# A change to a kernel

A Trainium2 kernel in Tile for eight cores. Each change is traced through the code before it is run; then its result is given, and at the end why.

## The reference

~~~python
import numpy as np
import jax
import jax.numpy as jnp
def _softmax(x, axis=-1):
    return jax.nn.softmax(x, axis=axis)
def _gelu(x):
    return jax.nn.gelu(x, approximate=True)
def _silu(x):
    return jax.nn.silu(x)
def _sigmoid(x):
    return jax.nn.sigmoid(x)
def _layernorm(x, axis=-1, eps=1e-05):
    m = jnp.mean(x, axis=axis, keepdims=True)
    v = jnp.var(x, axis=axis, keepdims=True)
    return (x - m) / jnp.sqrt(v + eps)
def _scatter_add(tgt, idx, src, axis=0):
    return tgt.at[idx].add(src)
def _segment_sum(src, seg, n):
    return jax.ops.segment_sum(src, seg, n)
kernel_name = 'mk_macaron_d1_jaxref_r8_2dbc9f'
def setup_float32(seed: int=0):
    np.random.seed(seed)
    _w = jnp.asarray
    def _L0_attn_setup():
        import jax, jax.numpy as jnp
        import numpy as np
        B, S, EMB = (2, 256, 512)
        NHEADS, KVHEADS, HEAD_D = (32, 8, 128)
        SPLITS = (NHEADS * HEAD_D, KVHEADS * HEAD_D, KVHEADS * HEAD_D)
        key = jax.random.key(0)
        k1, k2, k3 = jax.random.split(key, 3)
        q = jax.random.normal(k1, (B, S, EMB), dtype=jnp.float32)
        w_qkv = jax.random.normal(k2, (sum(SPLITS), EMB), dtype=jnp.float32) * 0.02
        w_dense = jax.random.normal(k3, (EMB, NHEADS * HEAD_D), dtype=jnp.float32) * 0.02
        return {'q': q, 'w_qkv': w_qkv, 'w_dense': w_dense}
    _L0_attn_in = _L0_attn_setup()
    def _L0_ffn_setup():
        import jax, jax.numpy as jnp
        import numpy as np
        HIDDEN = 512
        MOE_INTER = 128
        SHARED_INTER = 512
        NUM_EXPERTS = 16
        TOP_K = 2
        def _moe_forward(x, gate_w, w_gate_up, w_down, shared_w_gate_up, shared_w_down):
            orig_shape = x.shape
            x2 = x.reshape(-1, orig_shape[-1])
            gu_s = x2 @ shared_w_gate_up.T
            g_s, u_s = jnp.split(gu_s, 2, axis=-1)
            shared_out = jax.nn.silu(g_s) * u_s @ shared_w_down.T
            logits = x2 @ gate_w.T
            probs = jax.nn.softmax(logits, axis=-1)
            topk_vals, topk_idx = jax.lax.top_k(probs, TOP_K)
            topk_vals = topk_vals / jnp.sum(topk_vals, axis=-1, keepdims=True)
            combine = jnp.sum(jax.nn.one_hot(topk_idx, NUM_EXPERTS, dtype=x2.dtype) * topk_vals[..., None], axis=1)
            gu = jnp.einsum('th,eih->eti', x2, w_gate_up)
            g, u = jnp.split(gu, 2, axis=-1)
            act = jax.nn.silu(g) * u
            out_e = jnp.einsum('eti,ehi->eth', act, w_down)
            moe_out = jnp.einsum('eth,te->th', out_e, combine)
            return (moe_out + shared_out).reshape(orig_shape)
        key = jax.random.key(0)
        ks = jax.random.split(key, 6)
        s = 0.02
        hidden_states = jax.random.normal(ks[0], (2, 256, HIDDEN), dtype=jnp.float32)
        gate_w = jax.random.normal(ks[1], (NUM_EXPERTS, HIDDEN), dtype=jnp.float32) * s
        w_gate_up = jax.random.normal(ks[2], (NUM_EXPERTS, 2 * MOE_INTER, HIDDEN), dtype=jnp.float32) * s
        w_down = jax.random.normal(ks[3], (NUM_EXPERTS, HIDDEN, MOE_INTER), dtype=jnp.float32) * s
        shared_w_gate_up = jax.random.normal(ks[4], (2 * SHARED_INTER, HIDDEN), dtype=jnp.float32) * s
        shared_w_down = jax.random.normal(ks[5], (HIDDEN, SHARED_INTER), dtype=jnp.float32) * s
        return {'hidden_states': hidden_states, 'gate_w': gate_w, 'w_gate_up': w_gate_up, 'w_down': w_down, 'shared_w_gate_up': shared_w_gate_up, 'shared_w_down': shared_w_down}
    _L0_ffn_in = _L0_ffn_setup()
    _d = {'L0_attn_q': _L0_attn_in['q'], 'L0_attn_w_qkv': _L0_attn_in['w_qkv'], 'L0_attn_w_dense': _L0_attn_in['w_dense'], 'L0_ffn_gate_w': _L0_ffn_in['gate_w'], 'L0_ffn_w_gate_up': _L0_ffn_in['w_gate_up'], 'L0_ffn_w_down': _L0_ffn_in['w_down'], 'L0_ffn_shared_w_gate_up': _L0_ffn_in['shared_w_gate_up'], 'L0_ffn_shared_w_down': _L0_ffn_in['shared_w_down']}
    _x0 = _d['L0_attn_q']
    _d['L0_attn_q'] = jax.random.normal(jax.random.fold_in(jax.random.key(0), 1), (2, 512, 512), dtype=_x0.dtype)
    del _x0
    return _d
def reference_float32(L0_attn_q, L0_attn_w_qkv, L0_attn_w_dense, L0_ffn_gate_w, L0_ffn_w_gate_up, L0_ffn_w_down, L0_ffn_shared_w_gate_up, L0_ffn_shared_w_down):
    def _L0_attn_ref(q, w_qkv, w_dense):
        import jax, jax.numpy as jnp
        import numpy as np
        B, S, EMB = (2, 256, 512)
        NHEADS, KVHEADS, HEAD_D = (32, 8, 128)
        SPLITS = (NHEADS * HEAD_D, KVHEADS * HEAD_D, KVHEADS * HEAD_D)
        Bq, Sq, _ = q.shape
        qkv = q @ w_qkv.T
        qs, ks, vs = jnp.split(qkv, np.cumsum(SPLITS)[:-1], axis=-1)
        G = NHEADS // KVHEADS
        qh = qs.reshape(Bq, Sq, KVHEADS, G, HEAD_D)
        kh = ks.reshape(Bq, Sq, KVHEADS, HEAD_D)
        vh = vs.reshape(Bq, Sq, KVHEADS, HEAD_D)
        scale = 1.0 / jnp.sqrt(jnp.float32(HEAD_D))
        scores = jnp.einsum('bskgd,btkd->bkgst', qh, kh) * scale
        causal = jnp.tril(jnp.ones((Sq, Sq), dtype=bool))
        scores = jnp.where(causal, scores, jnp.finfo(scores.dtype).min)
        probs = jax.nn.softmax(scores, axis=-1)
        attn = jnp.einsum('bkgst,btkd->bskgd', probs, vh)
        attn = attn.reshape(Bq, Sq, NHEADS * HEAD_D)
        return attn @ w_dense.T
    def _L0_ffn_ref(hidden_states, gate_w, w_gate_up, w_down, shared_w_gate_up, shared_w_down):
        import jax, jax.numpy as jnp
        import numpy as np
        HIDDEN = 512
        MOE_INTER = 128
        SHARED_INTER = 512
        NUM_EXPERTS = 16
        TOP_K = 2
        def _moe_forward(x, gate_w, w_gate_up, w_down, shared_w_gate_up, shared_w_down):
            orig_shape = x.shape
            x2 = x.reshape(-1, orig_shape[-1])
            gu_s = x2 @ shared_w_gate_up.T
            g_s, u_s = jnp.split(gu_s, 2, axis=-1)
            shared_out = jax.nn.silu(g_s) * u_s @ shared_w_down.T
            logits = x2 @ gate_w.T
            probs = jax.nn.softmax(logits, axis=-1)
            topk_vals, topk_idx = jax.lax.top_k(probs, TOP_K)
            topk_vals = topk_vals / jnp.sum(topk_vals, axis=-1, keepdims=True)
            combine = jnp.sum(jax.nn.one_hot(topk_idx, NUM_EXPERTS, dtype=x2.dtype) * topk_vals[..., None], axis=1)
            gu = jnp.einsum('th,eih->eti', x2, w_gate_up)
            g, u = jnp.split(gu, 2, axis=-1)
            act = jax.nn.silu(g) * u
            out_e = jnp.einsum('eti,ehi->eth', act, w_down)
            moe_out = jnp.einsum('eth,te->th', out_e, combine)
            return (moe_out + shared_out).reshape(orig_shape)
        return _moe_forward(hidden_states, gate_w, w_gate_up, w_down, shared_w_gate_up, shared_w_down)
    x = L0_attn_q
    x = x + 0.5 * _L0_ffn_ref(_layernorm(x, axis=-1), L0_ffn_gate_w, L0_ffn_w_gate_up, L0_ffn_w_down, L0_ffn_shared_w_gate_up, L0_ffn_shared_w_down)
    x = x + _L0_attn_ref(_layernorm(x, axis=-1), L0_attn_w_qkv, L0_attn_w_dense)
    x = x + 0.5 * _L0_ffn_ref(_layernorm(x, axis=-1), L0_ffn_gate_w, L0_ffn_w_gate_up, L0_ffn_w_down, L0_ffn_shared_w_gate_up, L0_ffn_shared_w_down)
    return x
_drawn_inputs = setup_float32
def setup_float32(seed=0):
    import zlib
    import numpy as np
    out = dict(_drawn_inputs(seed))
    spreads = {}
    factors = {'L0_ffn_gate_w': 3.481, 'L0_ffn_w_gate_up': 3.236, 'L0_ffn_w_down': 3.238}
    for name, (base, spread) in spreads.items():
        noise = np.random.default_rng([zlib.crc32(name.encode()), seed]).standard_normal(out[name].shape)
        drawn = base * np.exp(spread * noise) if base else spread * noise
        out[name] = jnp.asarray(drawn.astype(out[name].dtype))
    for name, factor in factors.items():
        out[name] = (out[name] * factor).astype(out[name].dtype)
    return out
def setup_inputs():
    return {k: jnp.asarray(v).astype(jnp.bfloat16) for k, v in setup_float32(0).items()}
def reference(**inputs):
    out = reference_float32(**{k: v.astype(jnp.float32) for k, v in inputs.items()})
    return jax.tree.map(lambda v: v.astype(jnp.bfloat16), out)
~~~

## The kernel

This version passes the check below. Parts that the changes do not touch are left out, as marked.

~~~python
from concourse import mybir
import concourse.bass as bass
from concourse.masks import make_identity, make_causal_mask
BF = mybir.dt.bfloat16
F32 = mybir.dt.float32
AF = mybir.ActivationFunctionType
ALU = mybir.AluOpType
AX = mybir.AxisListType
EIGHT = ("core_a", "core_b", "hbm")
def input_shard_spec():
    return {
        "L0_attn_q": (None, EIGHT, None),
# ... lines 13 to 22 left out
class Scheduler:
# ... lines 24 to 33 left out
    def op(self, costs, fn, r=(), w=(), use=(), new=(), xfer=None, table=None):
        o = Op()
        o.costs, o.fn, o.reads, o.writes, o.new = costs, fn, list(r), list(w), list(new)
        o.uses = list(use) + [key for _, key in o.new]
        o.xfer, o.table, o.group = xfer, table, self.group
        o.lat = None if xfer is None else self.PRE + xfer + self.POST
        o.idx = len(self.ops)
        for tag, key in o.new:
            self.tag_of[key] = tag
        for key in o.uses:
            self.users.setdefault(key, []).append(o)
        o.preds = []
        for key in o.reads:
            o.preds += self.writer[key]
        for key in o.writes:
            self.writer.setdefault(key, []).append(o)
        for key in use:
            first = self.users[key][0]
            if first is not o:
                o.preds.append(first)
        o.preds = list({id(p): p for p in o.preds}.values())
        self.ops.append(o)
        return o
# ... lines 57 to 62 left out
    def levels(self):
        for o in self.ops:
            o.succs = []
        for o in self.ops:
            for p in o.preds:
                p.succs.append(o)
        for o in reversed(self.ops):
            best = 0.0
            if o.xfer is not None:
                o.lat = self.PRE + o.xfer + self.POST
# ... lines 73 to 79 stand in the diff
        table = None
        slot_free = {tag: [(0.0, i) for i in range(n)] for tag, n in self.slots.items()}
        slot_held = {}
        left = {key: len(u) for key, u in self.users.items()}
        waiting = [len(o.preds) for o in ops]
        ready = [o for o in ops if not o.preds]
        arrive = [0.0] * len(ops)
        order = []
        while ready:
            best = []
            for o in ready:
                t_slot = 0.0
                ok = True
                for tag, _ in o.new:
# ... lines 94 to 100 left out
                pick = None
                for eng, cost in o.costs.items():
                    t = max(free.get(eng, 0.0), t_slot)
                    for p in o.preds:
                        t = max(t, p.lat if p.xfer is not None else p.end + self.latency(p, p.eng, eng))
                    if eng == "S" and o.table and table not in o.table:
                        cost += self.TABLE
                    if pick is None or t + cost < pick[0]:
                        pick = (t + cost, t, eng)
# ... lines 110 to 112 left out
            _, o, pick = max((b for b in best if b[0] <= t0 + 0.06), key=lambda b: (prio(b[1]), -b[1].idx))
# ... lines 114 to 121 left out
            order.append(o)
            o.where = {}
            for tag, key in o.new:
                slot = min(slot_free[tag])
                slot_free[tag].remove(slot)
                slot_held[key] = [0.0, slot[1]]
                o.where[key] = slot[1]
            for key in o.uses:
                slot_held[key][0] = max(slot_held[key][0], o.end)
                left[key] -= 1
                if left[key] == 0:
                    slot_free[self.tag_of[key]].append(tuple(slot_held[key]))
            for s in o.succs:
                waiting[s.idx] -= 1
                if waiting[s.idx] == 0:
                    ready.append(s)
        assert len(order) == len(ops)
        order.sort(key=lambda o: o.start)
        return order, max(o.end for o in order)
def c_pe(*cols):
    return {"PE": sum(max(c, 64) for c in cols) / 1950.0 + 0.003 * len(cols)}
def c_v(n):
    return n / 960.0 + 0.065
def c_v2(n):
    return n / 1920.0 + 0.065
def c_s(n):
# ... lines 148 to 157 stand in the diff
class Kernel:
    def __init__(self, tc, ins, outs):
        self.tc, self.nc, self.ins, self.out = tc, tc.nc, ins, outs[0]
        self.S = Scheduler(SLOTS)
        self.T = {}
        self.n = 0
    def const(self, name, shape, dt):
        self.T[name] = self.cp.tile(shape, dt, name=name)
        return self.T[name]
    def take(self, tag, key, slot):
        shape, dt, pool = {
            "sc": ([128, 512], F32, self.ps),
            "mm": ([128, 512], F32, self.ps),
            "tp": ([128, 1024], BF, self.ps),
            "ex": ([128, 512], F32, self.ps),
            "sg": ([128, 512], F32, self.wk),
# ... lines 174 to 179 stand in the diff
    def op(self, costs, fn, r=(), w=(), use=(), new=(), xfer=None, table=None):
        def emit(o):
            for tag, key in new:
                if key not in self.T:
                    self.take(tag, key, o.where[key])
            fn(o.eng)
        return self.S.op(costs, emit, r, w, use, new, xfer, table)
    def copy(self, eng, out, in_):
        if eng == "V":
            self.nc.vector.tensor_copy(out, in_)
        elif eng == "P":
            self.nc.gpsimd.tensor_copy(out, in_)
        else:
            self.nc.scalar.copy(out, in_)
    def buffers(self):
# ... lines 195 to 247 stand in the diff
        nc, ins = self.nc, self.ins
        T = self.T
        x = ins["L0_attn_q"]
        gu = ins["L0_ffn_w_gate_up"].rearrange("e (m p) h -> p (e m) h", p=128)
        sgu = ins["L0_ffn_shared_w_gate_up"]
        wq = ins["L0_attn_w_qkv"]
        wd = ins["L0_ffn_w_down"]
        dma = nc.sync.dma_start
        self.const("x", [128, 512], BF)
        self.const("g_n", [16, 512], BF)
        self.const("gu_n", [128, 4, 512], BF)
        self.const("sgu_n", [128, 512], BF)
        self.const("dn_n", [128, 2, 4, 128], BF)
        self.const("sd_n", [128, 4, 64], BF)
        self.const("xr", [128, 2, 256], BF)
        self.const("qkv_n", [128, 6, 512], BF)
        self.const("wd_n", [128, 4, 512], BF)
# ... lines 265 to 269 left out
        self.load("g_n", lambda: dma(out=T["g_n"][:], in_=ins["L0_ffn_gate_w"][:, :]), 16384)
# ... lines 271 to 288 left out
    def attention_loads(self):
        nc, ins, T = self.nc, self.ins, self.T
# ... lines 291 to 296 left out
        self.op({"P": 0.2}, hold, r=[("X", ("ag0", 0))], w=["hold"])
        for key, lo, n in (("k", 4096, 128), ("v", 5120, 128), ("q", 0, 512)):
            m = {"q": 0, "k": 4, "v": 5}[key]
            def fn(lo=lo, n=n, m=m):
                dma(
                    out=T["qkv_n"][:, m : m + n // 128, :],
                    in_=wq[bass.ds(self.pid * n + lo, n), :].rearrange("(n p) h -> p n h", p=128),
                )
            self.load((key, "w_n"), fn, n * 1024, r=["hold"])
        self.load(
            "wd_n",
            lambda: dma(out=T["wd_n"][:], in_=ins["L0_attn_w_dense"].rearrange("(j p) c -> p j c", p=128)),
            524288,
            r=["hold"],
        )
    def identity(self):
        nc, T = self.nc, self.T
        self.const("ident", [128, 128], BF)
        self.const("mhalf", [128, 1], F32)
        def ident(eng):
            make_identity(nc, T["ident"][:])
            nc.gpsimd.memset(T["mhalf"][:], -0.5)
        self.op({"P": 0.7}, ident, w=["ident", "mhalf"])
    def constants(self):
# ... lines 321 to 327 stand in the diff
            self.const(f"act2{b}", [128, 512], BF)
# ... lines 329 to 346 stand in the diff
        def vec_consts(eng):
            nc.vector.tensor_scalar(T["identh"][:], T["ident"][:], 0.5, None, op0=ALU.mult)
            nc.vector.tensor_copy(T["identf"][:], T["ident"][:])
            pairs = lambda key: T[key][:].rearrange("p (w g) -> p w g", g=2)
# ... lines 351 to 365 stand in the diff
        fillers = []
        last = 0.0
        for i, o in enumerate(pe):
            gap = o.start - last
            if gap > 0.25 and last > 3.0:
                for q in pe[i:]:
                    if q.new and q.slot_at <= last:
                        break
                else:
                    q = None
                n = int((gap - 0.1) / 0.07)
                if q is not None:
                    fillers.append((last, q, n))
            last = o.end
        def fill(q, n):
            tag, key = q.new[0]
            if key not in T:
                self.take(tag, key, q.where[key])
            bank = T[key][:].bitcast(F32) if tag == "tp" else T[key][:]
            for _ in range(n):
                nc.tensor.matmul(bank[:, 0:128], lhsT=T["ident"][:], rhs=T["ident"][:], start=True, stop=True)
        todo = [(o.start, 1, lambda o=o: o.fn(o)) for o in order]
        todo += [(t, 0, lambda q=q, n=n: fill(q, n)) for t, q, n in fillers]
        todo.sort(key=lambda x: x[:2])
        for _, _, fn in todo:
            fn()
    def transposes(self, key, r, blocks, out, cols, cost_scale=1.0):
        nc, T = self.nc, self.T
        tp = ("tp", key)
# ... lines 395 to 398 left out
                nc.tensor.transpose(t[0:m, i * 128 : i * 128 + n], blk, T["ident"][0:n, 0:n])
        self.op(c_pe(*[128] * cols), pe, r=list(r) + ["ident"], w=[tp], new=[("tp", tp)])
        self.op(
# ... lines 402 to 405 left out
            use=[tp],
        )
    def ffn_tiles(self):
        for name, shape in (
            ("guT", [128, 4, 512]), ("sguT", [128, 4, 128]), ("dnT", [128, 2, 512]), ("sdT", [128, 512]), ("gT", [128, 4, 16]),
        ):
            self.const(name, shape, BF)
    def ffn_weights(self):
        T = self.T
        def rows(dst, src_key, src, m, key):
# ... lines 416 to 422 left out
        self.rows = rows
# ... lines 424 to 441 left out
    def attention_weights(self):
        T = self.T
        self.const("qkvT", [128, 4, 768], BF)
        self.const("wdT", [128, 4, 512], BF)
        for m in (4, 0, 5, 1, 2, 3):
            src = {4: "k", 5: "v"}.get(m, "q")
# ... lines 448 to 456 left out
    def first_norm(self):
        nc, T = self.nc, self.T
        for name, shape, dt in (
            ("st0", [128, 6], F32), ("mv0", [128, 2], F32), ("rstd0", [128, 1], F32), ("xn0", [128, 512], BF),
            ("ag0_src", [128, 2, 4, 64], BF), ("xT", [128, 4, 128], BF), ("ve0", [128, 1], F32),
        ):
# ... lines 463 to 482 left out
        tp = ("tp", "first")
# ... lines 484 to 500 left out
    def first_route(self):
        nc, T = self.nc, self.T
# ... lines 503 to 516 left out
        ex = ("ex", "first")
        def pe(eng):
            lg = T[ex]
            for kk in range(4):
                nc.tensor.matmul(lg[:, 0:16], lhsT=T["xT"][:, kk, :], rhs=T["gT"][:, kk, :], start=kk == 0, stop=kk == 3)
            for kk in range(4):
                nc.tensor.matmul(lg[:, 16:32], lhsT=T["ones"][:], rhs=T["gT"][:, kk, :], start=kk == 0, stop=kk == 3)
        self.op(c_pe(*[64] * 8), pe, r=["xT", "gT", "ones"], w=["lg0"], new=[("ex", ex)])
        for name, shape in (("gsum", [128, 16]), ("l0", [128, 16])):
            self.const(name, shape, F32)
        def logits(eng):
            nc.vector.tensor_copy(T["gsum"][:], T[ex][:, 16:32])
            self.logits("l0", 128, T[ex][:, 0:16], T["mv0"][:, 0:1], T["rstd0"][:])
# ... lines 530 to 536 stand in the diff
        out = T[dst][0:n, :]
        nc.vector.scalar_tensor_tensor(
            out=out, in0=T["gsum"][0:n, :], scalar=mean, in1=raw, op0=ALU.mult, op1=ALU.subtract, reverse1=True
        )
        nc.vector.tensor_scalar(out, out, rstd, None, op0=ALU.mult)
    def route(self, name, ex, logits, r, n):
# ... lines 543 to 549 stand in the diff
        def top(eng):
            nc.vector.max(t("m8")[0:n, :], logits())
            nc.vector.tensor_scalar(
                t("nmid")[0:n, :], t("m8")[0:n, 0:1], t("m8")[0:n, 1:2], -0.5, op0=ALU.add, op1=ALU.mult
            )
            nc.vector.tensor_scalar(t("msk")[0:n, :], logits(), t("m8")[0:n, 1:2], 0.5, op0=ALU.is_ge, op1=ALU.mult)
        self.op({"V": 0.6}, top, r=r, w=[("top", name)], use=[ex])
        self.op(
            {"S": 0.15},
            lambda eng: nc.scalar.activation(t("th")[0:n, :], logits(), AF.Tanh, bias=t("nmid")[0:n, :]),
            r=[("top", name)],
            w=[("th", name)],
# ... lines 562 to 610 stand in the diff
            if e < 2:
                self.op(
                    c_pe(*[512] * 4), lambda eng, g=g, e=e: proj(eng, g, "guT", e * 256), r=[xkey, ("guT", 2 * e)], w=[g],
                    new=[("sc", g)],
                )
                self.op(
                    c_pe(*[512] * 4), lambda eng, u=u, e=e: proj(eng, u, "guT", e * 256 + 128), r=[xkey, ("guT", 2 * e + 1), g],
# ... lines 618 to 630 stand in the diff
                self.op(
# ... lines 632 to 641 stand in the diff
                    c_pe(*[512] * 4), lambda eng, g=g: proj(eng, g, "sguT", 0), r=[xkey, "sguT"], w=[g], new=[("sc", g)]
                )
                self.op(
                    {"S": c_s(512)},
                    lambda eng, g=g, sg=sg: nc.scalar.activation(T[sg][0:64, :], T[g][0:64, :], AF.Silu),
                    r=[g], w=[sg], use=[g], new=[("sg", sg)], table=("silu",),
                )
                self.op(
                    {"V": c_v(512)},
                    lambda eng, g=g, sg=sg: nc.vector.tensor_mul(
                        *self.by_tile(s, b, T[f"act2{b}"][0:64, :], T[g][64:128, :], T[sg][0:64, :])
                    ),
                    r=[sg, ("act2", b)] + ([("ffn_done", 0, b)] if s else []), w=[a], use=[g, sg],
# ... lines 655 to 662 left out
        self.project_out(0 if s == 0 else 2, b, down, 3, acts + [("dnT", 0), ("dnT", 1), "sdT"], acts[:2])
        self.S.writer.setdefault(("ffn_done", s, b), []).extend(self.S.writer[("src", 0 if s == 0 else 2, b)])
    def project_out(self, r, b, mm, n, reads, use):
        nc, T = self.nc, self.T
        src = self.sources[r, b]
        for t in range(4):
            o = ("o", r, b, t)
            self.op(c_pe(*[512] * n), lambda eng, o=o, t=t: mm(eng, o, t), r=reads, w=[o], use=use, new=[("mm", o)])
            self.op(
                {"V": c_v(512), "S": c_s(512)},
# ... lines 673 to 719 stand in the diff
        n = f"_{r}_{b}"
        acc = lambda: T["xs" + n][:]
        self.const("xs" + n, [128, 256], F32)
# ... lines 723 to 732 stand in the diff
            ("xn", [128, 256], BF), ("hi", [128, 4, 64], BF), ("xhi", [128, 256], BF), ("xlo", [128, 256], BF),
        ):
            self.const(nm + n, shape, dt)
        t = lambda nm: T[nm + n]
        self.op({"V": 0.42}, lambda eng: nc.vector.bn_stats(t("st")[:], acc()), r=[("acc", r, b)], w=[("st", r, b)])
        def swap(eng):
            nc.tensor.matmul(T[ex][:, 256:262], lhsT=T["identf"][:], rhs=t("st")[:], start=True, stop=True)
            nc.tensor.matmul(T[ex][:, 262:268], lhsT=T["swapf"][:], rhs=t("st")[:], start=True, stop=True)
        self.op({"PE": 0.06}, swap, r=[("st", r, b), "vconst"], w=[("pr", r, b)], new=[("ex", ex)])
        def var(eng):
            nc.vector.bn_aggr(t("mv")[:], T[ex][:, 256:268])
            nc.vector.tensor_scalar(t("ve")[:], t("mv")[:, 1:2], 1e-5, None, op0=ALU.add)
        self.op({"V": 0.33}, var, r=[("pr", r, b)], w=[("ve", r, b)], use=[ex])
        self.op(
            {"P": 0.5},
# ... lines 748 to 750 left out
        self.op(
            {"V": 0.36},
            lambda eng: nc.vector.tensor_scalar(
                t("xn")[:], acc(), t("mv")[:, 0:1], t("mv")[:, 1:2], op0=ALU.subtract, op1=ALU.mult
# ... lines 755 to 757 left out
        region = lambda: T[ex][:, 384:512].bitcast(BF)
# ... lines 759 to 763 left out
        self.op(c_pe(128, 128), turn, r=[("xn", r, b)], w=[("t", r, b)], use=[ex])
# ... lines 765 to 767 left out
            {"V": 0.27}, lambda eng: nc.vector.tensor_copy(by_col(t("hi")[:]), by_row(region())), r=[("t", r, b)],
# ... lines 769 to 778 left out
            {"V": c_v(256)}, lambda eng: nc.vector.tensor_sub(t("xlo")[:], acc(), t("xhi")[:]), r=[("xhi", r, b)],
# ... lines 780 to 783 left out
    def second_route(self, b, ex, by_row, by_col):
        nc, T = self.nc, self.T
        n = f"_1_{b}"
        t = lambda nm: T[nm + n]
        tp = ("tp", "res", b)
        for nm, shape, dt in (("xp", [128, 2, 4, 64], BF), ("l", [64, 16], F32)):
            self.const(nm + n, shape, dt)
        def turn(eng):
            for x, nm in enumerate(("xhi", "xlo")):
                for c in range(2):
                    lo = x * 256 + c * 128
                    nc.tensor.transpose(T[tp][:, lo : lo + 128], t(nm)[:, c * 128 : c * 128 + 128], T["ident"][:])
        self.op(c_pe(*[128] * 4), turn, r=[("xhi", 1, b), ("xlo", 1, b)], w=[tp], new=[("tp", tp)])
        for x in range(2):
            self.op(
                {"V": c_v2(256), "S": c_s(256)},
                lambda eng, x=x: self.copy(
                    eng, by_col(t("xp")[:, x, :, :]), by_row(T[tp][:, x * 256 : x * 256 + 256])
                ),
                r=[tp], w=[("xp", b)], use=[tp],
            )
        def pe(eng):
            for i in range(8):
                nc.tensor.matmul(
                    T[ex][0:64, 272:288], lhsT=t("xp")[:, i // 4, i % 4, :], rhs=T["gT"][:, i % 4, :], start=i == 0, stop=i == 7
                )
        self.op({"PE": 0.5}, pe, r=[("xp", b), "gT"], w=[("lg", b)], use=[ex])
        self.op(
            {"PE": 0.05},
            lambda eng: nc.tensor.matmul(
                T[ex][0:64, 288:290], lhsT=T["evenf"][:], rhs=t("mv")[:], start=True, stop=True
            ),
            r=[("rstd", 1, b)], w=[("mv64", b)], use=[ex],
        )
        self.op(
            {"V": 0.4},
            lambda eng: self.logits("l" + n, 64, T[ex][0:64, 272:288], T[ex][0:64, 288:289], T[ex][0:64, 289:290]),
# ... lines 821 to 827 stand in the diff
        xa = lambda: X["ag", 0, b]
        for nm, shape in (("qkT", [128, 5, 512]), ("v", [128, 4, 128]), ("attnT", [128, 4, 512])):
            self.const(f"{nm}{b}", shape, BF)
        for nm in ("nmax", "ssum", "rsum"):
            self.const(f"{nm}{b}", [128, 4, 4, 1], F32)
        qkT, v, attnT, nmax, ssum, rsum = [T[f"{nm}{b}"] for nm in ("qkT", "v", "attnT", "nmax", "ssum", "rsum")]
        for m in (4, 0, 1, 5, 2, 3):
            o = ("qkv", b, m)
            if m == 5:
# ... lines 837 to 843 left out
                self.op(c_pe(*[128] * 16), pe, r=[xkey, ("qkvT", m)], w=[o], new=[("mm", o)])
# ... lines 845 to 866 left out
        for st in range(4):
            pT = ("pT", b, st)
            w = (st + 1) * 128
            per = 512 // w if st < 2 else 1
            for h0 in range(0, 4, per):
                heads = list(range(h0, h0 + per))
                sc, p = ("s", b, st, h0), ("p", b, st, h0)
# ... lines 874 to 882 left out
                self.op(
                    c_pe(*[w, 128] * per), scores, r=[("qkvo", b, 4), "mask"] + [("qkvo", b, h) for h in heads], w=[sc],
                    new=[("sc", sc)],
                )
                view = lambda key, w=w, per=per: T[key][:, 0 : per * w].rearrange("p (h w) -> p h w", h=per)
                self.op(
                    {"V": c_v(per * w)},
                    lambda eng, sc=sc, view=view, st=st, h0=h0, per=per: nc.vector.tensor_reduce(
# ... lines 891 to 899 left out
                for i in range(per):
                    self.op(
                        {"S": c_s(w) + 0.1}, lambda eng, i=i, exps=exps: exps(eng, i=i), r=[("max",) + sc], w=[("e",) + sc],
                        use=[sc] + ([p] if i else []), new=[("p", p)] if i == 0 else [], table=("exp",),
# ... lines 904 to 917 left out
            for h0, nh in [(0, 4)] if st < 2 else [(0, 2), (2, 2)]:
                tp = ("tp", b, st, h0)
# ... lines 920 to 930 left out
                self.op(
                    c_pe(*[128] * (nh * blk)), turn, r=[("pn", "s", b, st, g) for g in ps_], w=[tp],
                    use=[("p", b, st, g) for g in ps_], new=[("tp", tp)],
# ... lines 934 to 940 left out
                self.op(
                    {"V": c_v2(nh * blk * 128), "S": c_s(nh * blk * 128)}, back, r=[tp], w=[("pTw", b, st)],
                    use=[tp] + ([pT] if h0 else []), new=[] if h0 else [("pT", pT)],
# ... lines 944 to 963 left out
    def build(self):
# ... lines 965 to 973 left out
        for b in range(2):
            self.S.group = ("ffn0", b)
            self.ffn(0, b)
            self.after(0, b)
            self.S.group = ("attn", b)
            self.attention(b)
            self.after(1, b)
            self.S.group = ("ffn1", b)
            self.ffn(1, b)
            self.output(b)
        self.S.levels()
        order, _ = self.S.run(lambda o: o.level + BIAS.get(o.group, 0.0))
        self.keep_warm(order)
def kernel(tc, ins, outs):
    k = Kernel(tc, ins, outs)
    with (
        tc.sbuf_pool(name="const", bufs=1) as cp,
        tc.sbuf_pool(name="wk", bufs=2) as wk,
        tc.psum_pool(name="ps", bufs=2) as ps,
    ):
# ... lines 994 to 1001 stand in the diff
~~~

## The check

Each version is built for the chip and then run in the instruction-level simulator with its race detector on. The run must end, and the outputs must be finite and agree with the reference within bounds. A version can fail by a data race, a semaphore race, a deadlock, NaN or inf, wrong values, a read of memory that it has not written, or a refusal by the build. The simulator fills memory that was never written with NaN and refuses most reads of bytes that still belong to an earlier tile. Tile gives a tile its slot at its first write; tiles of one tag take their slots in the order in which the code first writes them, while other ready work may be reordered; a deadlock over slots is found when the kernel is built.

## Change 1, to the kernel above

~~~diff
--- before.py
+++ after.py
@@ -73,7 +73,7 @@
             e = min(o.costs, key=o.costs.get)
             for s in o.succs:
                 best = max(best, s.level + self.latency(o, e, min(s.costs, key=s.costs.get)))
-            o.level = best + o.costs[e]
+            o.level = best + o.costs[e] if e != "D" or o.succs == [] else 1e3 - o.idx
     def run(self, prio):
         ops = self.ops
         free = {}
@@ -148,10 +148,8 @@
     return n / 1200.0 + 0.055
 SLOTS = {
     "sc": 3, "mm": 2, "tp": 2, "ex": 1,
-    "sg": 3, "t1": 3, "act": 3, "p": 6, "pT": 3,
+    "sg": 3, "t1": 3, "act": 3, "p": 6, "pT": 3, "cb": 2,
 }
-def halves(r, b):
-    return ((0, 64), (1, 64)) if (r, b) == (2, 1) else ((0, 128),)
 BIAS = {
     ("ffn0", 0): 3.4, ("ffn0", 1): 0.0, ("attn", 0): -1.7, ("attn", 1): -7.9, ("ffn1", 0): -8.4, ("ffn1", 1): -6.9,
 }
@@ -174,6 +172,7 @@
             "t1": ([128, 512], F32, self.wk),
             "act": ([128, 512], BF, self.wk),
             "p": ([128, 512], BF, self.wk),
+            "cb": ([128, 2, 512], F32, self.wk),
             "pT": ([128, 4, 4, 128], BF, self.wk),
         }[tag]
         self.T[key] = pool.tile(shape, dt, name=f"{tag}{slot}", bufs=1)
@@ -195,53 +194,58 @@
         shapes = {}
         for b in range(2):
             shapes["ag0", b] = [128, 4, 512]
-        shapes["c0"] = [128, 2, 512]
+        shapes["c0",] = [1, 4096]
         for b in range(2):
-            shapes["c1", b] = [128, 512]
+            shapes["c1", b] = [1, 2048]
             for r in range(3):
-                for h, rows in halves(r, b):
-                    shapes["rs", r, b, h] = [rows, 8, 256] if r == 2 else [128, 256]
+                if (r, b) != (2, 1):
+                    shapes["rs", r, b] = [128, 256]
             for r in range(2):
                 shapes["ag", r, b] = [128, 4, 512]
-            for h, rows in halves(2, b):
-                shapes["ag", 2, b, h] = [rows, 8, 256]
+        shapes["ag", 2, 0] = [128, 8, 256]
+        for q in range(4):
+            shapes["part", q] = [128, 512]
         self.X = {}
         for key, shape in shapes.items():
-            name = "x_" + "_".join(str(c) for c in (key if isinstance(key, tuple) else (key,)))
-            self.X[key] = self.cp.tile(shape, BF, name=name)
-        self.slot = {key: i for i, key in enumerate(shapes)}
-        self.signal = {(r, b): len(shapes) + 2 * r + b for r in range(2) for b in range(2)}
+            self.X[key] = self.cp.tile(shape, BF, name="x_" + "_".join(map(str, key)))[:]
+        rows = self.cp.tile([128, 8, 512], BF, name="x_rows")
+        for q in range(4):
+            self.X["rows", q] = rows[q * 32 : q * 32 + 16]
+        self.slot = {key: i for i, key in enumerate(self.X)}
+        self.signal = {}
+        for r in range(3):
+            for b in range(2):
+                self.signal[r, b] = len(self.X) + len(self.signal)
         self.sources = {}
         for r in range(3):
             for b in range(2):
-                self.sources[r, b] = self.cp.tile([128, 4, 512], BF, name=f"src{r}{b}")
-        return [self.landing(key) for key in shapes]
-    def landing(self, key):
-        return self.X[key][0:32] if key == "c0" or key[0] == "c1" else self.X[key][:]
+                if r == 2:
+                    self.sources[r, b] = self.sources[0, b]
+                else:
+                    self.sources[r, b] = self.cp.tile([128, 4, 512], BF, name=f"src{r}{b}")
+        return list(self.X.values())
     def transfer(self, key):
-        if key == "c0" or key[0] == "c1":
-            return 0.18
-        return 0.728 if key in (("rs", 2, 1, 0), ("rs", 2, 1, 1), ("ag", 2, 1, 0), ("ag", 2, 1, 1)) else 1.456
+        return {"c0": 0.18, "c1": 0.09, "part": 0.364, "rows": 0.364}.get(key[0], 1.456)
     def send(self, key, src, r, dst=None, **pattern):
         def fn(eng):
-            buf = self.landing(key)
+            buf = self.X[key]
             sem = self.cc.sems[self.slot[key]]
             inc = self.cc.remote_dma_broadcast_einops(dst(buf) if dst else buf, src(), remote_sem=sem, **pattern)
             self.cc.wait_inc(sem, inc, acquire=[buf])
         self.op({"P": 0.1}, fn, r=r, w=[("X", key)], xfer=self.transfer(key))
     def send_sum(self, r, b):
-        src, dst = self.sources[r, b], self.X["rs", r, b, 0]
+        src, dst = self.sources[r, b], self.X["rs", r, b]
         def ready(eng):
             signal = self.cc.sems[self.signal[r, b]]
             inst = self.cc.remote_sem_update_broadcast(signal, release_for_reading=[src[:]])
             self.cc.wait_inc(signal, inst.ins.remote_sem_inc(), block_collective=True, acquire=[])
-            sem = self.cc.sems[self.slot["rs", r, b, 0]]
+            sem = self.cc.sems[self.slot["rs", r, b]]
             inc = self.cc.remote_dma_broadcast_einops(
-                dst[:], src[:].rearrange("p t h -> p (t h)"), remote_sem=sem, reduce="R (S p) (q f) -> S (p q) f",
+                dst, src[:].rearrange("p t h -> p (t h)"), remote_sem=sem, reduce="R (S p) (q f) -> S (p q) f",
                 sizes=dict(p=16, q=8), op=ALU.add,
             )
-            self.cc.wait_inc(sem, inc, acquire=[dst[:]], acquire_for_writing=[src[:]])
-        self.op({"P": 0.6}, ready, r=[("src", r, b)], w=[("X", ("rs", r, b, 0))], xfer=2.913)
+            self.cc.wait_inc(sem, inc, acquire=[dst], acquire_for_writing=[src[:]])
+        self.op({"P": 0.6}, ready, r=[("src", r, b)], w=[("X", ("rs", r, b))], xfer=2.913)
     def load(self, key, fn, nbytes, r=()):
         self.op({"D": nbytes / 330e3 + 0.02}, lambda eng: fn(), r=r, w=[key])
     def loads(self):
@@ -321,7 +325,7 @@
         nc, T = self.nc, self.T
         for name, shape, dt in (
             ("identh", [128, 128], BF), ("ones", [128, 128], BF), ("mask", [128, 128], BF), ("identf", [128, 128], F32),
-            ("swapf", [128, 128], F32), ("evenf", [128, 64], F32), ("sel", [128, 2, 128], BF), ("id2", [32, 16], BF),
+            ("swapf", [128, 128], F32), ("evenf", [128, 64], F32), ("zero", [128, 16], BF), ("blocks", [128, 16], BF),
         ):
             self.const(name, shape, dt)
         for b in range(2):
@@ -329,18 +333,10 @@
         def fill(key, ap, value, n, r=("ag0_src",)):
             self.op({"P": n / 1150.0 + 0.03}, lambda eng: nc.gpsimd.memset(ap(), value), r=r, w=[key])
         self.op({"V": 0.14}, lambda eng: nc.vector.memset(T["ones"][:], 1.0), w=["ones"])
-        fill("sel0", lambda: T["sel"][:], 0.0, 256)
-        zeros = []
-        for key, ap in [(("c0", b), self.X["c0"][:, b, :]) for b in range(2)] + [
-            (("c1", b), self.X["c1", b][:]) for b in range(2)
-        ]:
-            for lo, hi in ((32, 64), (64, 128)):
-                zeros.append((("cz", key), lambda ap=ap, lo=lo, hi=hi: ap[lo:hi, :]))
+        fill("zero", lambda: T["zero"][:], 0.0, 16)
         for b in range(2):
             fill(("act2", b), lambda b=b: T[f"act2{b}"][64:128, :], 0.0, 512)
         fill("sdT", lambda: T["sdT"][64:128, :], 0.0, 512)
-        for key, ap in zeros:
-            fill(key, ap, 0.0, 512)
         self.op(
             {"P": 0.4}, lambda eng: make_causal_mask(nc, T["mask"][:], mask_val=-1e30), r=["ag0_src"], w=["mask"]
         )
@@ -351,15 +347,10 @@
             for g in range(2):
                 nc.vector.tensor_copy(pairs("swapf")[:, :, g], pairs("ident")[:, :, 1 - g])
             nc.vector.tensor_copy(T["evenf"][:], pairs("ident")[:, :, 0])
-            nc.vector.tensor_add(T["id2"][:], T["ident"][0:32, 0:16], T["ident"][0:32, 16:32])
-        self.op({"V": 1.0}, vec_consts, r=["ident", "ag0_src"], w=["vconst"])
-        def sel(eng):
-            vpid = nc.vector.partition_id()
-            for e in range(2):
-                nc.vector.tensor_copy(
-                    T["sel"][0:32, e, :], T["id2"][:, bass.ds(vpid * 2 + e, 1)].to_broadcast([32, 128])
-                )
-        self.op({"V": 0.6}, sel, r=["vconst", "sel0"], w=["sel"])
+            nc.vector.tensor_reduce(
+                T["blocks"][:], T["identh"][:].rearrange("k (r p) -> k p r", p=16), axis=AX.X, op=ALU.max
+            )
+        self.op({"V": 1.1}, vec_consts, r=["ident", "ag0_src"], w=["vconst"])
     def keep_warm(self, order):
         nc, T = self.nc, self.T
         pe = [o for o in order if o.eng == "PE"]
@@ -530,7 +521,8 @@
         self.op({"V": 0.7}, logits, r=["lg0", "rstd0", "st0"], w=["logits0", "gsum"], use=[ex])
         self.route("0", ex, lambda: T["l0"][:], ["logits0"], 128)
         self.send(
-            "c0", lambda: T["cT0"][:].rearrange("p (b t) -> p b t", b=2), [("cT", "0")], repeat="R p b t -> S p b (R t)"
+            ("c0",), lambda: T["cT0"][:].bitcast(BF).rearrange("p (b t) -> p b t", b=2), [("cT", "0")],
+            rearrange="R (S e) b t -> S (b e R t)", sizes=dict(e=2), strict_dest=False,
         )
     def logits(self, dst, n, raw, mean, rstd):
         nc, T = self.nc, self.T
@@ -543,7 +535,7 @@
         nc, T = self.nc, self.T
         for nm, shape, dt in (
             ("m8", [128, 8], F32), ("nmid", [128, 1], F32), ("th", [128, 16], F32), ("msk", [128, 16], F32),
-            ("cw", [128, 16], F32), ("cc", [128, 32], BF), ("cT", [32, 128], BF),
+            ("cw", [128, 16], F32), ("cT", [16, 128], F32),
         ):
             self.const(nm + name, shape, dt)
         t = lambda nm: T[nm + name]
@@ -562,49 +554,48 @@
             use=[ex],
             table=("exp", "silu"),
         )
-        def weights(eng):
-            nc.vector.scalar_tensor_tensor(
+        self.op(
+            {"V": 0.1},
+            lambda eng: nc.vector.scalar_tensor_tensor(
                 out=t("cw")[0:n, :], in0=t("th")[0:n, :], scalar=1.0, in1=t("msk")[0:n, :], op0=ALU.add, op1=ALU.mult
-            )
-            nc.vector.tensor_copy(t("cc")[0:n, 0:16], t("cw")[0:n, :])
-            nc.vector.tensor_sub(t("cc")[0:n, 16:32], t("cw")[0:n, :], t("cc")[0:n, 0:16])
-        self.op({"V": 0.55}, weights, r=[("th", name)], w=[("cc", name)])
-        region = lambda: T[ex][0:32, 128:192].bitcast(BF)[:, 0:n]
-        self.op(
-            c_pe(128),
-            lambda eng: nc.tensor.transpose(region(), t("cc")[0:n, :], T["ident"][0:n, 0:n]),
-            r=[("cc", name)],
-            w=[("ccT", name)],
-            use=[ex],
-        )
-        self.op(
-            {"V": 0.13},
-            lambda eng: nc.vector.tensor_copy(t("cT")[:, 0:n], region()),
-            r=[("ccT", name)],
-            w=[("cT", name)],
-            use=[ex],
+            ),
+            r=[("th", name)], w=[("cw", name)],
+        )
+        region = lambda: T[ex][0:16, 128 : 128 + n]
+        self.op(
+            c_pe(256),
+            lambda eng: nc.tensor.transpose(region(), t("cw")[0:n, :], T["identf"][0:n, 0:n]),
+            r=[("cw", name), "vconst"], w=[("cwT", name)], use=[ex],
+        )
+        self.op(
+            {"V": 0.2}, lambda eng: nc.vector.tensor_copy(t("cT")[:, 0:n], region()), r=[("cwT", name)],
+            w=[("cT", name)], use=[ex],
         )
     def by_tile(self, s, b, out, *ins):
         if (s, b) != (1, 1):
             return (out, *ins)
-        order = "i (h q s p) -> i s h p q"
         return (
-            out.rearrange(order, h=2, q=2, s=8),
-            *[x.rearrange("i (s h p q) -> i s h p q", s=8, h=2, q=2) for x in ins],
+            out.rearrange("i (q s p) -> i s q p", q=4, s=8),
+            *[x.rearrange("i (s q p) -> i s q p", s=8, q=4) for x in ins],
         )
     def ffn(self, s, b):
         nc, T, X = self.nc, self.T, self.X
         if s == 0:
-            xkey, ckey = ("X", ("ag0", b)), ("X", "c0")
+            xkey, ckey = ("X", ("ag0", b)), ("X", ("c0",))
             xk = lambda kk: X["ag0", b][:, kk, :]
-            cT = lambda: X["c0"][:, b, :]
+            crow = X["c0",][:, b * 2048 : b * 2048 + 2048]
         else:
             xkey, ckey = ("X", ("ag", 1, b)), ("X", ("c1", b))
             xk = lambda kk: X["ag", 1, b][:, kk, :]
-            cT = lambda: X["c1", b][:]
-        ckeys = [ckey, ("cz", ("c0" if s == 0 else "c1", b))]
+            crow = X["c1", b]
+        cb = ("cb", s, b)
+        self.op(
+            {"P": 1.45},
+            lambda eng: nc.gpsimd.partition_broadcast(T[cb][:].rearrange("p e t -> p (e t)"), crow.bitcast(F32)),
+            r=[ckey], w=[cb], new=[("cb", cb)],
+        )
         for e in (0, 1, 2):
-            g, u, sg, t1, a, cb = [(nm, s, b, e) for nm in ("g", "u", "sg", "t1", "act", "cb")]
+            g, u, sg, t1, a = [(nm, s, b, e) for nm in ("g", "u", "sg", "t1", "act")]
             def proj(eng, key, wt, lo):
                 for kk in range(4):
                     nc.tensor.matmul(T[key][:], lhsT=T[wt][:, kk, lo : lo + 128], rhs=xk(kk), start=kk == 0, stop=kk == 3)
@@ -618,13 +609,6 @@
                     w=[u], new=[("sc", u)],
                 )
                 self.op(
-                    c_pe(512),
-                    lambda eng, cb=cb, e=e: nc.tensor.matmul(
-                        T[cb][:].bitcast(F32), lhsT=T["sel"][:, e, :], rhs=cT(), start=True, stop=True
-                    ),
-                    r=ckeys + ["sel", u], w=[cb], new=[("tp", cb)],
-                )
-                self.op(
                     {"S": c_s(512)}, lambda eng, g=g, sg=sg: nc.scalar.activation(T[sg][:], T[g][:], AF.Silu), r=[g], w=[sg],
                     use=[g], new=[("sg", sg)], table=("silu",),
                 )
@@ -632,10 +616,11 @@
                     {"V": c_v(512)}, lambda eng, u=u, sg=sg, t1=t1: nc.vector.tensor_mul(T[t1][:], T[u][:], T[sg][:]),
                     r=[u, sg], w=[t1], use=[u, sg], new=[("t1", t1)],
                 )
-                self.op(
-                    {"V": c_v(512)},
-                    lambda eng, a=a, t1=t1, cb=cb: nc.vector.tensor_mul(*self.by_tile(s, b, T[a][:], T[cb][:].bitcast(F32), T[t1][:])),
-                    r=[t1, cb], w=[a], use=[t1, cb], new=[("act", a)],
+                def weigh(eng, a=a, t1=t1, cb=cb, e=e):
+                    mul = (nc.vector if eng == "V" else nc.gpsimd).tensor_mul
+                    mul(*self.by_tile(s, b, T[a][:], T[cb][:, e, :], T[t1][:]))
+                self.op(
+                    {"V": c_v(512), "P": 1.2}, weigh, r=[t1, cb], w=[a], use=[t1, cb], new=[("act", a)],
                 )
             else:
                 self.op(
@@ -673,47 +658,61 @@
                 lambda eng, o=o, t=t: self.copy(eng, src[:, t, :], T[o][:]),
                 r=[o], w=[("src", r, b)], use=[o],
             )
-            for h, rows in halves(r, b):
-                last = 3 if rows == 128 else 2 * h + 1
-                if t == last and r < 2:
-                    self.send_sum(r, b)
-                elif t == last:
-                    self.send(
-                        ("rs", r, b, h), lambda h=h, n=rows // 32: src[:, h * n : h * n + n, :].rearrange("p t h -> p (t h)"),
-                        [("src", r, b)], rearrange="R (S p) (q f) -> S (p q) R f", sizes=dict(p=16, q=rows // 16),
-                    )
-    def residual_in(self, r, b, acc, lhsT):
-        nc, T = self.nc, self.T
-        m = f"_{r - 1}_{b}"
-        nc.tensor.matmul(acc, lhsT=lhsT, rhs=T["xhi" + m][:], start=True, stop=False)
-        nc.tensor.matmul(acc, lhsT=lhsT, rhs=T["xlo" + m][:], start=False, stop=False)
+            if (r, b) == (2, 1):
+                self.send(
+                    ("part", t), lambda t=t: src[:, t, :], [("src", r, b)], rearrange="R (S p) f -> S (R p) f",
+                    sizes=dict(p=16),
+                )
+        if (r, b) != (2, 1):
+            self.send_sum(r, b)
     def output(self, b):
         nc, T, X = self.nc, self.T, self.X
-        for h, rows in halves(2, b):
-            ex = ("ex", 2, b, h)
-            y = f"y_{b}_{h}"
-            acc = lambda ex=ex, rows=rows: T[ex][0:rows, 0:256]
-            def total(eng, h=h, rows=rows, acc=acc):
-                self.residual_in(2, b, acc(), T["ident"][:, h * rows : h * rows + rows])
-                for c in range(8):
-                    nc.tensor.matmul(
-                        acc(), lhsT=T["identh"][0:rows, 0:rows], rhs=X["rs", 2, b, h][:, c, :], start=False, stop=c == 7
-                    )
+        if b == 0:
+            y = self.const("y", [128, 256], BF)
             self.op(
-                c_pe(*[256] * 10), total, r=[("X", ("rs", 2, b, h)), ("xhi", 1, b), ("xlo", 1, b), "vconst"], w=[("acc", 2, b, h)],
-                new=[("ex", ex)],
-            )
-            self.const(y, [rows, 256], BF)
+                {"V": 0.34},
+                lambda eng: nc.vector.scalar_tensor_tensor(
+                    out=y[:], in0=X["rs", 2, 0], scalar=0.5, in1=T["xs_1_0"][:], op0=ALU.mult, op1=ALU.add
+                ),
+                r=[("X", ("rs", 2, 0)), ("acc", 1, 0)], w=["y"],
+            )
+            self.send(("ag", 2, 0), lambda: y[:], ["y"], repeat="R p f -> S p R f")
+            rows = self.out[0].rearrange("(r t) (g f) -> (t g) r f", r=8, g=2)
+            self.op({"D": 1.56}, lambda eng: nc.sync.dma_start(out=rows, in_=X["ag", 2, 0]), r=[("X", ("ag", 2, 0))])
+            return
+        for q in range(4):
+            acc = ("yq", q)
+            y = self.const(f"y{q}", [16, 512], BF)
+            def residual(eng, q=q, acc=acc):
+                out = T[acc][0:16, :]
+                nc.tensor.matmul(out, lhsT=T["zero"][:], rhs=T["guT"][:, 0, :], start=True, stop=False)
+                for g in range(2):
+                    pick = T["ident"][:, q * 32 + g : q * 32 + 32 : 2]
+                    for part in ("xhi_1_1", "xlo_1_1"):
+                        nc.tensor.matmul(out[:, g * 256 : g * 256 + 256], lhsT=pick, rhs=T[part][:], start=False, stop=False)
             self.op(
-                {"V": c_v(256), "S": c_s(256)}, lambda eng, y=y, acc=acc: self.copy(eng, T[y][:], acc()),
-                r=[("acc", 2, b, h)], w=[("y", b, h)], use=[ex],
-            )
-            self.send(("ag", 2, b, h), lambda y=y: T[y][:], [("y", b, h)], repeat="R p f -> S p R f")
-            def store(eng, h=h):
-                n = 128 // rows
-                rows_out = self.out[b].rearrange("(r h t) (g f) -> h (t g) r f", r=8, h=n, g=2)
-                nc.sync.dma_start(out=rows_out[h], in_=X["ag", 2, b, h][:])
-            self.op({"D": 0.1}, store, r=[("X", ("ag", 2, b, h))])
+                c_pe(512, *[256] * 4), residual, r=[("xhi", 1, 1), ("xlo", 1, 1), "zero", ("src", 2, 1)], w=[("yr", q)],
+                new=[("sc", acc)],
+            )
+            self.op(
+                c_pe(512),
+                lambda eng, q=q, acc=acc: nc.tensor.matmul(
+                    T[acc][0:16, :], lhsT=T["blocks"][:], rhs=X["part", q], start=False, stop=True
+                ),
+                r=[("yr", q), ("X", ("part", q)), "vconst"], w=[acc], use=[acc],
+            )
+            for eng, lo in (("V", 0), ("S", 256)):
+                self.op(
+                    {eng: c_v(256)},
+                    lambda eng, acc=acc, y=y, lo=lo: self.copy(eng, y[:, lo : lo + 256], T[acc][0:16, lo : lo + 256]),
+                    r=[acc], w=[("y", q)], use=[acc],
+                )
+            self.send(("rows", q), lambda y=y: y[:], [("y", q)], repeat="R p f -> S p R f")
+            rows = self.out[1].rearrange("(r q p) f -> q p r f", r=8, q=4)[q]
+            self.op(
+                {"D": 0.4}, lambda eng, q=q, rows=rows: nc.sync.dma_start(out=rows, in_=X["rows", q]),
+                r=[("X", ("rows", q))],
+            )
     def after(self, r, b):
         nc, T, X = self.nc, self.T, self.X
         ex = ("ex", r, b)
@@ -723,10 +722,10 @@
         def begin(eng):
             old = T["xr"][:, b, :] if r == 0 else T[f"xs_{r - 1}_{b}"][:]
             nc.vector.scalar_tensor_tensor(
-                out=acc(), in0=X["rs", r, b, 0][:], scalar=0.5 if r == 0 else 1.0, in1=old, op0=ALU.mult, op1=ALU.add
-            )
-        self.op(
-            {"V": 0.34}, begin, r=[("X", ("rs", r, b, 0)), "xr" if r == 0 else ("acc", r - 1, b)], w=[("acc", r, b)],
+                out=acc(), in0=X["rs", r, b], scalar=0.5 if r == 0 else 1.0, in1=old, op0=ALU.mult, op1=ALU.add
+            )
+        self.op(
+            {"V": 0.34}, begin, r=[("X", ("rs", r, b)), "xr" if r == 0 else ("acc", r - 1, b)], w=[("acc", r, b)],
         )
         for nm, shape, dt in (
             ("st", [128, 6], F32), ("st2", [128, 2, 6], F32), ("mv", [128, 2], F32), ("ve", [128, 1], F32),
@@ -821,7 +820,10 @@
             r=[("lg", b), ("mv64", b), "gsum"], w=[("logits", b)], use=[ex],
         )
         self.route(f"_{b}", ex, lambda: t("l")[:], [("logits", b)], 64)
-        self.send(("c1", b), lambda: T[f"cT_{b}"][:, 0:64], [("cT", f"_{b}")], repeat="R p t -> S p (R t)")
+        self.send(
+            ("c1", b), lambda: T[f"cT_{b}"][:, 0:64].bitcast(BF), [("cT", f"_{b}")], rearrange="R (S e) t -> S (e R t)",
+            sizes=dict(e=2), strict_dest=False,
+        )
     def attention(self, b):
         nc, T, X = self.nc, self.T, self.X
         xkey = ("X", ("ag", 0, b))
@@ -994,8 +996,8 @@
         k.cp, k.wk, k.ps = cp, wk, ps
         bufs = k.buffers()
         with tc.collective(
-            replica_groups=[list(range(8))], shared_outs=bufs, shared_ins=[k.sources[r, b][:] for r in range(2) for b in range(2)],
-            sems=len(bufs) + 4
+            replica_groups=[list(range(8))], shared_outs=bufs, shared_ins=[src[:] for src in k.sources.values()],
+            sems=len(bufs) + len(k.signal)
         ) as cc, tc.manual_schedule():
             k.cc = cc
             k.build()
~~~

### Trace

1. The hunks, in the diff's order.
- `levels`: loads on "D" that have successors get priority `1e3 - o.idx`.
- `SLOTS`/`take`: new tag "cb", 2 slots of [128, 2, 512] F32; `halves` goes.
- `buffers`: c0 is [1, 4096] and c1 [1, 2048]; rs(2,1) goes; "part" ×4 and "rows" ×4 appear; `sources[2, b]` becomes `sources[0, b]`; six signals.
- `send`/`send_sum`: X holds access patterns; three-part keys.
- Constants: "zero" and "blocks" replace "sel", "id2" and the memsets of c0/c1.
- `route`: fp32 weights are transposed into ex columns 128 onward; cT is [16, 128] F32.
- `by_tile`/`ffn`: `partition_broadcast` into cb replaces the select matmul; `weigh` runs on V or P.
- `project_out`/`output`: (2,0) uses a reducing sum, (2,1) four row parts.
- `after`, c1 send, `kernel`: keys, patterns, lists of shared buffers.

2. Priority. The conditional covers the whole sum: `best + o.costs[e]`, or 1e3 minus the index. Predecessors such as the hold op inherit about 1e3. Could this invert a dependence? `ready` takes only ops whose `waiting` count is zero, so only order among ready ops moves. Output stores have no successors and keep the ordinary level.

3. Combine weights, first route. cT0 is [16, 128] F32; bitcast gives 256 BF elements, split as b=2, t=128, which is 64 fp32 values per batch. "R (S e) b t -> S (b e R t)" with e=2 gives S=8 and a destination of 2·2·8·128 = 4096 elements, the shape of c0. For b=1, `crow` is elements 2048..4095; as F32 that is 1024 = 2 experts × 512 tokens, token index R·64+t. For c1: 64 F32 are 128 BF, and 2·8·128 = 2048. The row order equals `T[cb][:, e, :]`. Each core receives rows 2S and 2S+1, its own experts, in place of the former selector with `vpid * 2 + e`.

4. The transpose. Input cw is F32, `identf` is F32, and the PSUM output is F32, which meets the Trainium skill's rule that a transpose writes its input dtype. For n=128 it takes columns 128..255, for n=64 columns 128..191. Other ex regions are 0..31, 256..267, 272..289 and 384..511, so nothing overlaps. Does its start flag break an open group? The logits groups end before `th`, and `cw` depends on `th`. `identf` comes from "vconst", which the op now reads.

5. cb. Source row on partition 0 in SBUF, output 128 partitions in SBUF, on gpsimd: legal as to memory. Its writer is the remote c0/c1 transfer, acquired in `send`, and the op reads `ckey`. Both `weigh` ops use it, so the slot stays held until expert 1 is done. Can two slots lock up? Four keys exist; (1,0) comes after (0,0) has been consumed and (1,1) after (0,1), and neither early key waits on a late one. No cycle. Closures: `cb` and `crow` are bound once per `ffn` call, and `weigh` binds `a, t1, cb, e` as defaults.

6. `weigh` on gpsimd reads cb and t1, both in SBUF; no PSUM operand is left. A Pool reader follows a Pool broadcast across Q7 cores; the skill demands a semaphore there, and Tile produces semaphores from tracked accesses.

7. Token order for (1,1). Inputs are `(s q p)`: local token 16q+p of core s. Output columns are `(q s p)`, so tile q has 128 rows s·16+p. "R (S p) f -> S (R p) f" puts source R's 16 rows at R·16. `blocks[k, p]` is the maximum over r of `identh[k, 16r+p]`, thus 0.5 where k mod 16 = p. The product sums eight sources, halved. That agrees with the reference.

8. Residual for (1,1). Partition 2·token+g of xhi holds half g. Columns `q*32+g : q*32+32 : 2` number 16, the p-th being 32q+2p+g, so row p of half g is token 16q+p. First trip q=0, g=0: columns 0,2..30; last q=3, g=1: 97..127. The zero matmul writes all 512 columns of 16 rows with start, later ones add. Does another matmul clear the bank between "yr" and the block sum? Each acc has its own "sc" tile, and a filler uses a bank only before its op. `guT` is finite, and ("src",2,1) comes after the projections of `ffn(1, 1)`, which read it. The group ends with `stop=True` before the copies.

9. V and S copy columns 0..255 and 256..511 of one bank. The skill says such reads collide even at disjoint columns. They have no edge in the scheduler. Is there one elsewhere? Tile serializes same-bank accesses of two engines within a tensor, so the accesses are ordered. Both ops write `("y", q)`, and the send takes both as predecessors.

10. Output layout. rows q is [16, 8, 512] at partitions 32q..32q+15, four disjoint ranges. `(r q p) f -> q p r f`, index q, has the same shape and tokens r·64+16q+p. For b=0: y is 0.5·rs plus xs_1_0, sent as [128, 8, 256], stored as `(t g) r f`, the layout formerly used for 128 rows.

11. Reuse of src0b. (2,b) overwrites what peers read in the sum (0,b). Could a peer still be reading? A peer's ag(0,b) needs its sum (0,b); ag(1,b), which feeds `ffn(1, b)`, needs every peer's stage 1, which follows stage 0. So every peer's read finished before the new write, and `acquire_for_writing=[src[:]]` names the buffer for reuse. The second sum uses its own signal and semaphore. For (2,1), part t reads columns t while copy t+1 writes other columns; its predecessors include copies 0..t.

12. Semaphores: X has 2+1+2+5+4+1+4+4 = 23 entries, plus 6 signals, 29; signal indices start at 23. `signal[2, 1]` is never used, so nothing waits on it. `shared_ins` lists src00 and src01 twice; whether the builder minds is not shown.

13. Space per partition, visible tiles. Loads 20992, weights 18560, X 59904, sources 16384, attention 20864, work 41984, stage tiles 12928, second route 2176, routes 2304, first stage 3328, constants 4448, y tiles 4608. Total 208480 bytes, against about 208 KiB. It fits by about 4,300 bytes; tiles in the omitted lines could eat into that, but none is visible.

14. Removed names. "sel", "id2", the ("cz", …) keys, `landing` and `residual_in` have no remaining printed user. The zeroing of c0/c1 served the 128-row contraction, which has gone; the broadcast reads only received bytes.

15. Weighing. No printed line yields a fault. The riskiest new access is the rewrite of src0b under remote readers, closed by the dependence through ag(1,b) and by `acquire_for_writing`. Leftover doubts are build matters: the duplicate shared inputs and the narrow SBUF margin. The forecast is that the version passes.

Verdict before the run: it passes the check (chance of passing: 73 in 100).

### Result

The version produced NaN or inf.

~~~text
concourse.bass_interp.WorkerFailure: Worker process crashed during simulation: 2 (exit code 1), 3 (exit code 1), 4 (exit code 1), 5 (exit code 1), 6 (exit code 1), 7 (exit code 1), 8 (exit code 1)
Worker 2 raised bass_rust.NonfiniteError: cT0_172 has 1 nan elements, 0.1953125%
(The other workers' errors are in this exception's `raised`, and on stderr.)
~~~

## Trying a fix

The message says that worker 2 met 1 NaN in `cT0_172`, 0.1953125%, which is 1 of 512 elements. `cT0` is a finite F32 tile, but the first send reads it as `T["cT0"][:].bitcast(BF)`: 256 BF elements a row, and two rows, one receiver's slice, make 512. The lower 16 bits of an fp32 weight are mantissa bits; when the eight under the top one are all ones and the rest are not zero, they spell a bf16 NaN. The `bitcast(BF)` in the change sets it off. The c1 send has the same slip. A repair must move the weights as fp32. Typing the source alone would leave BF landing buffers, so both ends of c0 and c1 become F32, with halved element counts.

~~~diff
--- before.py
+++ after.py
@@ -195,7 +195,7 @@
         for b in range(2):
             shapes["ag0", b] = [128, 4, 512]
-        shapes["c0",] = [1, 4096]
+        shapes["c0",] = [1, 2048]
         for b in range(2):
-            shapes["c1", b] = [1, 2048]
+            shapes["c1", b] = [1, 1024]
             for r in range(3):
                 if (r, b) != (2, 1):
@@ -208,5 +208,6 @@
         self.X = {}
         for key, shape in shapes.items():
-            self.X[key] = self.cp.tile(shape, BF, name="x_" + "_".join(map(str, key)))[:]
+            dt = F32 if key[0] in ("c0", "c1") else BF
+            self.X[key] = self.cp.tile(shape, dt, name="x_" + "_".join(map(str, key)))[:]
         rows = self.cp.tile([128, 8, 512], BF, name="x_rows")
         for q in range(4):
@@ -522,5 +523,5 @@
         self.route("0", ex, lambda: T["l0"][:], ["logits0"], 128)
         self.send(
-            ("c0",), lambda: T["cT0"][:].bitcast(BF).rearrange("p (b t) -> p b t", b=2), [("cT", "0")],
+            ("c0",), lambda: T["cT0"][:].rearrange("p (b t) -> p b t", b=2), [("cT", "0")],
             rearrange="R (S e) b t -> S (b e R t)", sizes=dict(e=2), strict_dest=False,
         )
@@ -584,5 +585,5 @@
             xkey, ckey = ("X", ("ag0", b)), ("X", ("c0",))
             xk = lambda kk: X["ag0", b][:, kk, :]
-            crow = X["c0",][:, b * 2048 : b * 2048 + 2048]
+            crow = X["c0",][:, b * 1024 : b * 1024 + 1024]
         else:
             xkey, ckey = ("X", ("ag", 1, b)), ("X", ("c1", b))
@@ -592,5 +593,5 @@
         self.op(
             {"P": 1.45},
-            lambda eng: nc.gpsimd.partition_broadcast(T[cb][:].rearrange("p e t -> p (e t)"), crow.bitcast(F32)),
+            lambda eng: nc.gpsimd.partition_broadcast(T[cb][:].rearrange("p e t -> p (e t)"), crow),
             r=[ckey], w=[cb], new=[("cb", cb)],
         )
@@ -822,5 +823,5 @@
         self.route(f"_{b}", ex, lambda: t("l")[:], [("logits", b)], 64)
         self.send(
-            ("c1", b), lambda: T[f"cT_{b}"][:, 0:64].bitcast(BF), [("cT", f"_{b}")], rearrange="R (S e) t -> S (e R t)",
+            ("c1", b), lambda: T[f"cT_{b}"][:, 0:64], [("cT", f"_{b}")], rearrange="R (S e) t -> S (e R t)",
             sizes=dict(e=2), strict_dest=False,
         )
~~~

Every read of the weights is now fp32 and finite, so no half word is taken for a number. The counts match: 2·2·8·64 = 2048 for c0 and 2·8·64 = 1024 for c1, with the same bytes, space and semaphore counts. The new risk is a shared buffer list of mixed dtypes. Everything after the first weight transfer is still unproven: the Pool broadcast, the reused source tiles and the row parts of the last output could hide a second fault. Chance of passing: 80 in 100.

The patched version passed the check.

The run confirms that with F32 on both ends of c0 and c1 the NaN report is gone and nothing later fails; it was not run on a chip. The same bytes move as before, so the patch quiets the check rather than changing the data. It gives up no part of the change. "A repair must move the weights as fp32" is too strong: the kernel before the change sent them as true bfloat16 pairs, formed in `cc` and sent from `cT`. The c1 hunk was not tested alone.

## Why change 1 failed

The rule, which the slice size in the message supports, is that the simulator tests the source of a transfer like this one, a broadcast with `rearrange` and no `reduce`, in the dtype of the access pattern that is sent, not in the dtype that the tile is declared with. Before the change, `cc` held bfloat16 values made by `tensor_copy` and `tensor_sub`, so each 16-bit element was a number in its own right. With equal dtypes on both sides there is no cast, and `crow.bitcast(F32)` restored the words. On a chip the bytes would arrive intact; only the checker objects.

The trace in hindsight. Step 3 went wrong. It wrote "64 F32 are 128 BF" and closed on lengths, layout and expert rows; it never asked what number the low half of an fp32 weight is when read as bfloat16. The check printed above the diff lists "NaN or inf" among the failures, and the diff shows both the F32 type of `cT` and the bitcast at the send, so the question could be put before the run.

Step 15's "No printed line yields a fault" is therefore false, and its riskiest access, the rewrite of src0b, was not the cause. Its two build doubts, the repeated shared inputs and the narrow SBUF margin, stand equally in the patched version, which built and passed. The slice counts of step 3, the 23 and 29 of step 12 and the 208480 bytes of step 13 hold on recount.

To carry over. When a change sends data through a bitcast to another float dtype, check that each element is finite in the bitcast's dtype as well as the byte layout: the low half of an fp32 value, for one, can read as a bfloat16 NaN to a checker that tests the transfer's source.
